# A change to a kernel

A Trainium2 kernel in raw Bass. Each change is traced through the code before it is run; then its result is given, and at the end why.

## The inputs

From the reference program:

~~~python
kernel_name = 'mk_recurrent_d1_jaxref_r8_d548a4'
~~~

The reference program's inputs, by name, type and shape:

~~~text
L0_attn_X: float32 [4, 1024, 128]
L0_attn_Wq: float32 [128, 1024]
L0_attn_Wk: float32 [128, 1024]
L0_attn_Wv: float32 [128, 1024]
L0_attn_Wpost: float32 [1024, 128]
L0_ffn_weight: float32 [128, 128]
L0_ffn_bias: float32 [128]
~~~

## The kernel

This version passes the check below. Parts that the changes do not touch are left out, as marked.

~~~python
from contextlib import ExitStack
import concourse.bass as bass
from concourse import mybir
def gated_attention_kernel(nc, x, wq, wk, wv, wpost, ffn_w, ffn_b, ident_in, neg_eye_in, out):
    F32, F32R = mybir.dt.float32, mybir.dt.float32r
    ALU, ACT, AX = mybir.AluOpType, mybir.ActivationFunctionType, mybir.AxisListType
    P = 128
    B, S, D = x.shape
    HD = wq.shape[1]
    DH = 64
    HP = HD // (2 * DH)
    NP = B * HP
    NT = B * S // P
    KT = S // P
    HALF = 512
    NS = 2 * NP
    QT = HALF // P
    NB = S // P
    QBK = 4
    LN_EPS, Q_EPS, Q_MAX, QB = 1e-5, 1e-30, 7.5, 32
    xn_d = nc.dram_tensor("xn_scratch", (NT, P, D), F32, kind="Internal").ap()
    gate_d = nc.dram_tensor("gate_scratch", (NT, P, D), F32, kind="Internal").ap()
    att_d = nc.dram_tensor("att_scratch", (NP, P, S), F32, kind="Internal").ap()
    x_t = x.rearrange("b (t p) d -> p (b t) d", p=P)
    out_t = out.rearrange("b (t p) d -> p (b t) d", p=P)
    xn_t = xn_d.rearrange("t p d -> p t d")
    gate_t = gate_d.rearrange("t p d -> p t d")
    def extras(s, r):
        n, half = s // 2, s % 2
        before, behind = [], []
        if half == 0:
            if n + 1 < NP and r < 2:
                before.append(("qk"[r], n + 1, 0))
                behind.append(("qk"[r], n + 1, 1))
            if r == 2 and n > 0:
                behind.append(("turn_x", n - 1))
            if r == 3 and n > 0:
                before.append(("ffn", n - 1))
        else:
            if n + 1 < NP and r == 0:
                before.append(("v", n + 1, 0))
                behind.append(("v", n + 1, 1))
            if r == 1 and n == 0:
                before.append(("w",))
            if r == 1 and n % HP in (4, 5) and n // HP + 1 < B:
                behind.append(("x", n // HP + 1, n % HP - 4))
        if r == 2 - half and s > 0:
            before.append(("den", s - 1))
        if r == 2 and half == 1:
            before.append(("quant", n))
        if r == 3 and s + 1 < NS:
            behind.append(("turn", s + 1))
        return before, behind
    FILLS = [("v", 0, 0), ("v", 0, 1), ("turn", 0)]
# ... lines 55 to 61 left out
    own = [slice(0, DH), slice(DH, P)]
    halves = (slice(0, HALF), slice(HALF, S))
    with ExitStack() as ctx:
        sb = lambda n, s, d=F32: ctx.enter_context(nc.sbuf_tensor(n, s, d))
        sem = lambda n: ctx.enter_context(nc.semaphore(n))
        w_q, w_k, w_v = (sb(f"w_{n}", [P, HD]) for n in "qkv")
        xT = [sb(f"xTs{b}", [P, S]) for b in range(B)]
        q_hi, q_lo, k_hi, k_lo = ([sb(f"{n}{z}", [P, S], F32R) for z in (0, 1)] for n in ("q_hi", "q_lo", "k_hi", "k_lo"))
        max_rows = [sb(f"max_rows{z}", [P, HALF], F32R) for z in (0, 1)]
        ones_r = sb("ones_r", [P, P], F32R)
        vals = [sb(f"vals{z}", [P, KT, P]) for z in (0, 1)]
        probs = [sb(f"probs{k}", [P, 2, HALF]) for k in range(KT)]
        prob_sum = [sb(f"prob_sum{z}", [P, 2, HALF]) for z in (0, 1)]
        raw = [sb(f"raw{z}", [P, HALF]) for z in (0, 1)]
        inv = [sb(f"inv_sum{z}", [P, HALF]) for z in (0, 1)]
        att = [sb(f"att{z}", [P, HALF]) for z in (0, 1)]
        half_maxes = sb("half_maxes", [P, 2, QT, 2])
        maxes = sb("maxes", [P, 2, DH])
        ident = sb("ident2", [P, P])
        ones = sb("ones", [P, DH])
        neg_eye = sb("neg_eye", [P, QT])
        x_in = sb("x_in", [P, NB, D])
        squares = sb("squares", [P, NB, D])
        xn = [sb(f"xn{b}", [P, NB, D]) for b in range(B)]
# ... lines 86 to 93 left out
        ffn_wT = sb("ffn_wT", [P, D])
        quant_T = sb("quant_T", [P, D])
        bias = sb("bias", [P, D])
        gate = [sb(f"gate{z}", [P, D]) for z in (0, 1)]
        scores = [ctx.enter_context(nc.psum_tensor(f"scores{u}", [P, 2, HALF], F32)) for u in (0, 1)]
        acc = ctx.enter_context(nc.psum_tensor("acc", [P, HALF], F32))
        peaks = ctx.enter_context(nc.psum_tensor("peaks", [P, 2, HALF], F32))
        extra = ctx.enter_context(nc.psum_tensor("extra", [P, HALF], F32))
# ... lines 102 to 104 left out
        x0_loaded = [sem(f"x0_loaded{k}") for k in (0, 1)]
        summed, means_ready, squared, centred = sem("summed"), sem("means_ready"), sem("squared"), sem("centred")
        var_summed, var_ready, root_ready = sem("var_summed"), sem("var_ready"), sem("root_ready")
        inverse_ready, refined, xn_ready, ln_saved = sem("inverse_ready"), sem("refined"), sem("xn_ready"), sem("ln_saved")
        block_maxima, block_scales, block_inverses = sem("block_maxima"), sem("block_scales"), sem("block_inverses")
        xT_ready = sem("xT_ready")
        blocks_step, unscaled, quant_step, w_quantised = sem("blocks_step"), sem("unscaled"), sem("quant_step"), sem("w_quantised")
        gate_stored = [sem(f"gate_stored{z}") for z in (0, 1)]
        consts_set = sem("consts_set")
        first_filled = sem("first_filled")
        extra_filled, extra_read = sem("extra_filled"), sem("extra_read")
# ... lines 116 to 118 left out
        scores_ready, probs_ready, probs_summed = sem("scores_ready"), sem("probs_ready"), sem("probs_summed")
        pv_done, acc_read = sem("pv_done"), sem("acc_read")
        inverted, normalised = sem("inverted"), sem("normalised")
        stored = [sem(f"stored{z}") for z in (0, 1)]
        block = ctx.enter_context(nc.Block())
        N_SET = 5
        first = {("x", 0, 0): scores[0][:, 0, :], ("q", 0, 0): acc[:, :], ("k", 0, 0): extra[:, :],
                 ("x", 0, 1): scores[0][:, 1, :], ("q", 0, 1): scores[1][:, 0, :], ("k", 0, 1): scores[1][:, 1, :]}
        FIRST = list(first)
        FIRST_PEAKS = (0, 2, 4, 6, 1, 3, 5, 7)
        parts = [(0, 0, NB // 2), (0, NB // 2, NB // 2)] + [(b, 0, NB) for b in range(1, B)]
        def part_of(b, k):
            return k if b == 0 else b + 1
        def high_number(use):
            name, n, half = use
            return 4 * n + 1 + ("qk".index(name) + 2 * half if n == 0 else 2 * "qk".index(name) + half)
        def above(eng, s, value):
            if value > 0:
                eng.wait_ge(s, value)
        def is_filled(eng, use):
            if use in first:
                eng.wait_ge(first_filled, FIRST.index(use) + 1)
            else:
                eng.wait_ge(extra_filled, fill_number[use] + 1)
        def bank(use):
            return first.get(use, extra[:, :])
        def is_read(eng, use):
            eng.wait_ge(extra_read, number[use] + 1)
        @block.sync
        def _(sp):
            def load_x(b):
                sp.dma_start(x_in[:, :, :], x[b].rearrange("(t p) d -> p t d", p=P)).then_inc(x_loaded, 16)
            def save_xn(b):
                sp.wait_ge(xn_ready, 2 * b + 2)
                sp.dma_start(xn_d[b * NB:(b + 1) * NB, :, :].rearrange("t p d -> p t d"), xn[b][:, :, :]).then_inc(ln_saved, 16)
            for k in (0, 1):
                ts = slice(k * NB // 2, (k + 1) * NB // 2)
                sp.dma_start(x_in[:, ts, :], x[0].rearrange("(t p) d -> p t d", p=P)[:, ts, :]).then_inc(x0_loaded[k], 16)
            for w, src in ((w_q, wq), (w_k, wk), (w_v, wv)):
                sp.dma_start(w[:, 0:P], src[:, 0:P]).then_inc(w0_loaded, 16)
            sp.dma_start(ffn_in[:, :], ffn_w).then_inc(ffn_w_loaded, 16)
            sp.dma_start(ident[:, :], ident_in).then_inc(ident_loaded, 16)
            for w, src in ((w_q, wq), (w_k, wk), (w_v, wv)):
                sp.dma_start(w[:, P:HD], src[:, P:HD]).then_inc(w_loaded, 16)
            sp.dma_start(neg_eye[:, :], neg_eye_in).then_inc(consts_loaded, 16)
            sp.dma_start(bias[:, :], ffn_b.rearrange("(a d) -> a d", a=1).broadcast_to([P, D])).then_inc(consts_loaded, 16)
            save_xn(0)
            load_x(1)
            def store_gate(t):
                is_read(sp, ("ffn", t))
                sp.dma_start(gate_d[t, :, :], gate[t % 2][:, :]).then_inc(gate_stored[t % 2], 16)
            def store_att(s):
                sp.wait_ge(normalised, s + 1)
                sp.dma_start(att_d[s // 2, :, halves[s % 2]], att[s % 2][:, :]).then_inc(stored[s % 2], 16)
            for s in range(NS):
                n, half = s // 2, s % 2
                if half == 1 and n % HP == 4 and n // HP + 1 < B:
                    save_xn(n // HP + 1)
                    if n // HP + 2 < B:
                        load_x(n // HP + 2)
                if s > 1:
                    store_att(s - 2)
                if half == 0 and n > 0:
                    store_gate(n - 1)
            store_att(NS - 2)
            store_att(NS - 1)
            store_gate(NP - 1)
            for z in (0, 1):
                sp.wait_ge(stored[z], 16 * NP)
                sp.wait_ge(gate_stored[z], 16 * NP // 2)
            sp.wait_ge(ln_saved, 16 * B)
        @block.tensor
        def _(pe):
            mm = nc.tensor.matmul
            col = [(0, 0), (0, DH)]
            row = [(0, 0), (DH, 0)]
            def fill(use):
                if use in first:
                    return first[use], first_filled
                above(pe, extra_read, number[use])
                return extra[:, :], extra_filled
            def has_xT(b, half):
                if b == 0:
                    pe.wait_ge(xT_ready, half + 1)
                else:
                    is_read(pe, ("x", b, 1))
            def project(use):
                name, n, half = use
                z, at = n % 2, (n % HP) * P
                w, filled = fill(use)
                pe.wait_ge(w_loaded if n > 0 else w0_loaded, 48)
                has_xT(n // HP, half)
                weights = w_q if name == "q" else w_k
                for h in (0, 1):
                    last = mm(w[own[h], :], weights[:, at + h * DH:at + (h + 1) * DH], xT[n // HP][:, halves[half]],
                              start=True, stop=True, tile_position=col[h])
                last.then_inc(filled, 1)
            def project_v(use):
                _, n, half = use
                at = (n % HP) * P
                w, filled = fill(use)
                pe.wait_ge(w_loaded if n > 0 else w0_loaded, 48)
                has_xT(n // HP, 1)
                for t in range(QT):
# ... lines 223 to 241 left out
            def turn(use):
                w, filled = fill(use)
                pe.wait_ge(maxima_ready, use[1] + 1)
                for h in (0, 1):
                    last = mm(w[own[h], 0:P], maxes[:, h, :], ident[:, :], start=True, stop=True, tile_position=col[h])
                last.then_inc(filled, 1)
# ... lines 248 to 254 left out
            def ffn(use):
                w, filled = fill(use)
                is_read(pe, ("turn_x", use[1]))
                mm(w[:, 0:D], quant_T[:, :], ffn_wT[:, :], start=True, stop=True).then_inc(filled, 1)
            def run(use):
                kind = use[0]
                if kind in ("q", "k"):
                    project(use)
                elif kind == "v":
                    project_v(use)
                elif kind == "x":
                    transpose_x(use)
                elif kind == "den":
                    sums(use)
                elif kind == "turn":
                    turn(use)
                elif kind == "turn_x":
                    turn_square(use, quant[use[1] % 2][:, :])
                elif kind == "quant":
                    pass
                elif kind == "w":
                    turn_square(use, ffn_wq[:, :])
                else:
                    ffn(use)
# ... lines 279 to 306 left out
            def weigh(s, j):
                if j == 0:
                    above(pe, acc_read, s)
                    is_read(pe, ("v", s // 2, 1))
                pe.wait_ge(probs_ready, 8 * s + j + 1)
                for h in (0, 1):
                    last = mm(acc[own[h], :], vals[(s // 2) % 2][:, j, own[h]], probs[j][:, h, :],
                              start=(j == 0), stop=(j == KT - 1), tile_position=col[h])
                last.then_inc(pv_done, 1)
# ... lines 316 to 359 left out
                        run(use)
            weigh(NS - 1, 6)
            weigh(NS - 1, 7)
            for use in (("den", NS - 1), ("turn_x", NP - 1), ("ffn", NP - 1)):
                run(use)
        @block.scalar
        def _(act):
            sa = nc.scalar
            def negate_means(p):
                b, t0, nt = parts[p]
                act.wait_ge(summed, p + 1)
                sa.activation(stats[:, 5, b, t0:t0 + nt], stats[:, 0, b, t0:t0 + nt], ACT.Copy, scale=-1.0 / D).then_inc(means_ready, 1)
            def centre(p):
                b, t0, nt = parts[p]
                act.wait_ge(means_ready, p + 1)
                for t in range(t0, t0 + nt):
                    last = sa.activation(x_in[:, t, :], x_in[:, t, :], ACT.Identity, bias=stats[:, 5, b, t:t + 1])
                last.then_inc(centred, 1)
            def square(p):
                b, t0, nt = parts[p]
                act.wait_ge(centred, p + 1)
                sa.activation(squares[:, t0:t0 + nt, :], x_in[:, t0:t0 + nt, :], ACT.Square).then_inc(squared, 1)
            def root(p):
                b, t0, nt = parts[p]
                act.wait_ge(var_summed, p + 1)
                var = stats[:, 1, b, t0:t0 + nt]
                sa.activation(var, var, ACT.Identity, scale=1.0 / D, bias=eps[:, :]).then_inc(var_ready, 1)
                act.wait_ge(var_ready, p + 1)
                sa.activation(stats[:, 2, b, t0:t0 + nt], var, ACT.Sqrt).then_inc(root_ready, 1)
            def scale_rows(b, part):
                act.wait_ge(refined, 4 * part_of(b, 0) + 4)
                for t in range(4 * part, 4 * part + 4):
                    last = sa.activation(xn[b][:, t, :], x_in[:, t, :], ACT.Copy, scale=stats[:, 3, b, t:t + 1])
                last.then_inc(xn_ready, 1)
            def unscale(t):
                act.wait_ge(block_inverses, t // NB + 1)
                act.wait_ge(extra_read, number["quant", t])
                for c in range(QBK):
                    last = sa.activation(extra[:, 2 * P + c * QB:2 * P + (c + 1) * QB], xn[t // NB][:, t % NB, c * QB:(c + 1) * QB],
                                         ACT.Copy, scale=blk_inv[:, t, c:c + 1])
                last.then_inc(unscaled, 1)
            def copy_xT(use):
                _, b, half = use
                is_filled(act, use)
                sa.copy(xT[b][:, halves[half]], bank(use)).then_inc(xT_ready, 1)
            def copy_xT_later(use):
                _, b, half = use
                is_filled(act, use)
                sa.copy(xT[b][:, halves[half]], bank(use)).then_inc(extra_read, 1)
            def high(use):
                name, n, half = use
                is_filled(act, use)
                dst = (q_hi if name == "q" else k_hi)[n % 2]
                sa.copy(dst[:, halves[half]], bank(use)).then_inc(highs_ready, 1)
            def copy_v(use):
                _, n, half = use
                is_filled(act, use)
                sa.copy(vals[n % 2][:, half * QT:(half + 1) * QT, :].rearrange("p t e -> p (t e)"), bank(use)).then_inc(extra_read, 1)
            def copy_sums(s):
                above(act, normalised, s - 1)
                is_filled(act, ("den", s))
                sa.copy(inv[s % 2][:, :], extra[:, :]).then_inc(extra_read, 1)
            def copy_square(use, dst):
                is_filled(act, use)
                sa.copy(dst[:, :], extra[:, 0:P]).then_inc(extra_read, 1)
            def copy_acc(s):
                act.wait_ge(pv_done, 8 * s + 8)
                above(act, normalised, s - 1)
                sa.copy(raw[s % 2][:, :], acc[:, :]).then_inc(acc_read, 1)
            def exps(s, j):
                act.wait_ge(scores_ready, 8 * s + j + 1)
                if s > 0:
                    act.wait_ge(pv_done, 8 * (s - 1) + j + 1)
                    act.wait_ge(probs_summed, 7 * (s - 1) + max(1, j))
                sa.activation(probs[j][:, :, :], scores[j % 2][:, :, :], ACT.Exp, scale=DH ** -0.5).then_inc(probs_ready, 1)
# ... lines 435 to 447 left out
            for s in range(NS):
# ... lines 449 to 451 left out
                for r in range(4):
# ... lines 453 to 479 left out
                            copy_square(("turn_x", n - 1), quant_T)
                    if half == 1 and r == 1:
                        unscale(n)
                    if later < B:
                        if half == 0 and r == 3 and n % HP == 2:
                            negate_means(part_of(later, 0))
                            centre(part_of(later, 0))
# ... lines 487 to 490 left out
                        if half == 1 and r > 1 and n % HP == 3:
                            scale_rows(later, r - 2)
            copy_acc(NS - 1)
            copy_sums(NS - 1)
            copy_square(("turn_x", NP - 1), quant_T)
        @block.gpsimd
        def _(pool):
            gp = nc.gpsimd
            gp.memset(ones[:, :], 1.0).then_inc(consts_set, 1)
            gp.memset(ones_r[:, :].bitcast(F32), 1.0).then_inc(consts_set, 1)
            gp.memset(maxes[:, :, :], 0.0).then_inc(consts_set, 1)
            gp.memset(exponent[:, :].bitcast(mybir.dt.int32), 0x7F800000).then_inc(consts_set, 1)
            gp.memset(eps[:, :], LN_EPS).then_inc(consts_set, 1)
            def normalise(s):
                pool.wait_ge(inverted, 4 * s + 4)
                pool.wait_ge(acc_read, s + 1)
                above(pool, stored[s % 2], 16 * (s // 2))
                gp.tensor_tensor(att[s % 2][:, :], raw[s % 2][:, :], inv[s % 2][:, :], ALU.mult).then_inc(normalised, 1)
            def refine(p):
                b, t0, nt = parts[p]
                var, r, t = (stats[:, k, b, t0:t0 + nt] for k in (1, 3, 4))
                pool.wait_ge(inverse_ready, p + 1)
                gp.tensor_tensor(t, r, r, ALU.mult).then_inc(refined, 1)
                pool.wait_ge(refined, 4 * p + 1)
                gp.tensor_tensor(t, t, var, ALU.mult).then_inc(refined, 1)
                pool.wait_ge(refined, 4 * p + 2)
                gp.tensor_scalar(t, t, -0.5, 1.5, ALU.mult, ALU.add).then_inc(refined, 1)
                pool.wait_ge(refined, 4 * p + 3)
                gp.tensor_tensor(r, r, t, ALU.mult).then_inc(refined, 1)
            def floor_blocks(b):
                blocks = blk_max[:, b * NB:(b + 1) * NB, :]
                pool.wait_ge(block_maxima, b + 1)
                gp.tensor_scalar(blocks, blocks, 1.0 / Q_MAX, Q_EPS, ALU.mult, ALU.max).then_inc(block_scales, 1)
            refine(0)
            refine(1)
            for s in range(NS):
                later = s // 2 // HP + 1
                for j in range(1, KT):
                    if s == 0 and j == 7:
                        floor_blocks(0)
                    if later < B and s % 2 == 1:
                        if s // 2 % HP == 3 and j == 5:
                            refine(part_of(later, 0))
                        if s // 2 % HP == 4 and j == 7:
                            floor_blocks(later)
                    pool.wait_ge(probs_ready, 8 * s + j + 1)
                    if j == 1 and s > 1:
                        is_filled(pool, ("den", s - 2))
                    if j > 1:
                        pool.wait_ge(probs_summed, 7 * s + j - 1)
                    before = probs[0] if j == 1 else prob_sum[s % 2]
                    gp.tensor_tensor(prob_sum[s % 2][:, :, :], before[:, :, :], probs[j][:, :, :], ALU.add).then_inc(probs_summed, 1)
                    if j == 5 and s > 1:
                        normalise(s - 2)
            normalise(NS - 2)
            normalise(NS - 1)
        @block.vector
        def _(dve):
# ... lines 549 to 556 left out
            def sum_squares(p):
                b, t0, nt = parts[p]
                dve.wait_ge(squared, p + 1)
                v.tensor_reduce(stats[:, 1, b, t0:t0 + nt], squares[:, t0:t0 + nt, :], AX.X, ALU.add).then_inc(var_summed, 1)
            def invert_root(p):
                b, t0, nt = parts[p]
                dve.wait_ge(root_ready, p + 1)
                v.reciprocal(stats[:, 3, b, t0:t0 + nt], stats[:, 2, b, t0:t0 + nt]).then_inc(inverse_ready, 1)
            def centre_first(p):
                _, t0, nt = parts[p]
                rows = x_in[:, t0:t0 + nt, :]
                dve.wait_ge(means_ready, p + 1)
                v.tensor_tensor(rows, rows, stats[:, 5, 0, t0:t0 + nt].unsqueeze(2).broadcast_to([P, nt, D]), ALU.add).then_inc(centred, 1)
            def scale_first(p):
                _, t0, nt = parts[p]
                dve.wait_ge(refined, 4 * p + 4)
                v.tensor_tensor(xn[0][:, t0:t0 + nt, :], x_in[:, t0:t0 + nt, :],
                                stats[:, 3, 0, t0:t0 + nt].unsqueeze(2).broadcast_to([P, nt, D]), ALU.mult).then_inc(xn_ready, 1)
            def block_max(b):
                dve.wait_ge(xn_ready, 2 * b + 2)
                v.tensor_reduce(blk_max[:, b * NB:(b + 1) * NB, :].rearrange("p t c -> p (t c)"),
                                xn[b][:, :, :].rearrange("p t (c q) -> p (t c) q", q=QB), AX.X, ALU.max,
                                apply_absolute_value=True).then_inc(block_maxima, 1)
            def block_inverse(b):
                ts = slice(b * NB, (b + 1) * NB)
                dve.wait_ge(block_scales, b + 1)
                v.reciprocal(blk_inv[:, ts, :], blk_max[:, ts, :]).then_inc(block_inverses, 1)
            n_blocks = [0]
            def block_step(ins):
                n_blocks[0] += 1
                ins.then_inc(blocks_step, 1)
                dve.wait_ge(blocks_step, n_blocks[0])
            def blocks_w():
                dve.wait_ge(ffn_w_loaded, 16)
                block_step(v.tensor_reduce(blk_max[:, NT, :], ffn_in[:, :].rearrange("p (c q) -> p c q", q=QB), AX.X, ALU.max,
                                           apply_absolute_value=True))
                block_step(v.tensor_scalar(blk_max[:, NT, :], blk_max[:, NT, :], 1.0 / Q_MAX, Q_EPS, ALU.mult, ALU.max))
                block_step(v.reciprocal(blk_inv[:, NT, :], blk_max[:, NT, :]))
            def quantise(before, part, src, dst, q, g, tile, done_sem):
# ... lines 596 to 599 left out
                def step(ins):
                    ins.then_inc(quant_step, 1)
                    done[0] = done[0] + 1
                    dve.wait_ge(quant_step, done[0])
                h, f = (t[:, :] for t in tmp)
                BIG = 1.5 * 2.0 ** 24
# ... lines 606 to 612 left out
                else:
# ... lines 614 to 616 left out
                    step(v.scalar_tensor_tensor(g, q, -2.0, f, ALU.mult, ALU.add))
                    v.tensor_tensor(blocked(dst), blocked(g), spread(blk_max), ALU.mult).then_inc(done_sem, 1)
            def quantise_tile(t, part):
                if part == 0:
                    dve.wait_ge(unscaled, t + 1)
                quantise(9 + 8 * t, part, None, quant[t % 2][:, :], extra[:, 2 * P:3 * P], extra[:, 3 * P:4 * P],
                         t, extra_read)
            def gate_argument(t):
                is_filled(dve, ("ffn", t))
                above(dve, gate_stored[t % 2], 16 * (t // 2))
                v.tensor_tensor(gate[t % 2][:, :], extra[:, 0:D], bias[:, :], ALU.add).then_inc(extra_read, 1)
            def low(use):
                name, n, half = use
                z, cols = n % 2, halves[half]
                dve.wait_ge(highs_ready, high_number(use))
                hi, lo = (q_hi, q_lo) if name == "q" else (k_hi, k_lo)
                v.tensor_tensor(lo[z][:, cols], bank(use), hi[z][:, cols], ALU.subtract
                                ).then_inc(lows_ready if use in first else extra_read, 1)
            def reduce_peaks(s, f):
                dve.wait_ge(peaks_filled, 8 * s + f + 1)
                v.tensor_reduce(half_maxes[:, :, f // 2, f % 2], peaks[:, :, :], AX.X, ALU.max).then_inc(peaks_read, 1)
            def join_maxima(s):
                dve.wait_ge(peaks_read, 8 * s + 8)
                v.tensor_reduce(maxes[:, :, 0:QT], half_maxes[:, :, :, :], AX.X, ALU.max).then_inc(maxima_ready, 1)
            def spread_rows(s):
                is_filled(dve, ("turn", s))
                v.tensor_tensor(max_rows[s % 2][:, :].rearrange("r (k p) -> r k p", k=QT),
                                extra[:, 0:P].unsqueeze(1).broadcast_to([P, QT, P]),
                                neg_eye[:, :].unsqueeze(2).broadcast_to([P, QT, P]), ALU.mult).then_inc(extra_read, 1)
            def invert(s, c):
                if c == 0:
                    is_read(dve, ("den", s))
                cols = slice(c * P, (c + 1) * P)
                v.reciprocal(inv[s % 2][:, cols], inv[s % 2][:, cols]).then_inc(inverted, 1)
            def first_reduce(i):
                f = FIRST_PEAKS[i]
                dve.wait_ge(peaks_filled, i + 1)
                v.tensor_reduce(half_maxes[:, :, f // 2, f % 2], (peaks if i % 2 == 0 else scores[0])[:, :, :], AX.X, ALU.max
                                ).then_inc(peaks_read, 1)
# ... lines 656 to 719 left out
                    if r == 3 and next_step:
                        join_maxima(s + 1)
                        spread_rows(s + 1)
            for s in (NS - 2, NS - 1):
                for c in range(4):
                    invert(s, c)
            gate_argument(NP - 1)
    with ExitStack() as ctx:
        sb = lambda n, s, d=F32: ctx.enter_context(nc.sbuf_tensor(n, s, d))
        sem = lambda n: ctx.enter_context(nc.semaphore(n))
        TC = HALF // P
        NC = NT // TC
        NL = 4
        HL = HP // NL
        assert S == 2 * HALF
        att_in = [sb(f"att_in{z}", [P, HP, HALF]) for z in (0, 1)]
        gel = [sb(f"gelu{z}", [P, HP, HALF]) for z in (0, 1)]
        wp = sb("wp", [P, HP, D])
        gate_in, gate_out = sb("gate_in", [P, NT, D]), sb("gate_out", [P, NT, D])
        xs, xns, os = ([sb(f"{n}{z}", [P, TC, D]) for z in (0, 1)] for n in ("x_res", "xn_res", "res"))
        pp = [ctx.enter_context(nc.psum_tensor(f"post{z}", [P, HALF], F32)) for z in (0, 1)]
        wp_loaded, gate_loaded, gate_done = sem("wp_loaded"), sem("gate_loaded"), sem("gate_done")
        att_loaded = [[sem(f"att_loaded{z}{k}") for k in range(NL)] for z in (0, 1)]
        rest_loaded = [sem(f"rest_loaded{z}") for z in (0, 1)]
        gelu_done, post_done, result_done = sem("gelu_done"), sem("post_done"), sem("result_done")
        res_step = sem("res_step")
        written = [sem(f"written{z}") for z in (0, 1)]
        block = ctx.enter_context(nc.Block())
        @block.sync
        def _(sp):
            sp.dma_start(gate_in[:, :, :], gate_t).then_inc(gate_loaded, 16)
            for c in range(NC):
                z, i = c % 2, c // 2
                for k in range(NL):
                    if c > 1:
                        sp.wait_ge(gelu_done, c * NL + (k + 1 - 2 * NL))
                    sp.dma_start(att_in[z][:, k * HL:(k + 1) * HL, :],
                                 att_d[i * HP + k * HL:i * HP + (k + 1) * HL, :, z * HALF:(z + 1) * HALF].rearrange("h p s -> p h s")
                                 ).then_inc(att_loaded[z][k], 16)
                if c == 0:
                    sp.dma_start(wp[:, :, :], wpost.rearrange("(h p) d -> p h d", p=P)).then_inc(wp_loaded, 16)
                if c > 1:
                    sp.wait_ge(result_done, c - 1)
                for dst, src in ((xs, x_t), (xns, xn_t)):
                    sp.dma_start(dst[z][:, :, :], src[:, c * TC:(c + 1) * TC, :]).then_inc(rest_loaded[z], 16)
        @block.scalar
        def _(act):
            act.wait_ge(gate_loaded, 16)
            nc.scalar.activation(gate_out[:, :, :], gate_in[:, :, :], ACT.Silu).then_inc(gate_done, 1)
            for c in range(NC):
                z, i = c % 2, c // 2
                if c > 1:
                    act.wait_ge(post_done, c - 1)
                for k in range(NL):
                    act.wait_ge(att_loaded[z][k], i * 16 + 16)
                    hs = slice(k * HL, (k + 1) * HL)
                    nc.scalar.activation(gel[z][:, hs, :], att_in[z][:, hs, :], ACT.Gelu).then_inc(gelu_done, 1)
        @block.tensor
        def _(pe):
            pe.wait_ge(wp_loaded, 16)
            for c in range(NC):
                z = c % 2
                pe.wait_ge(gelu_done, c * NL + NL)
                if c > 1:
                    pe.wait_ge(result_done, c - 1)
                for t in range(TC):
                    for h in range(HP):
                        last = nc.tensor.matmul(pp[z][:, t * D:(t + 1) * D], gel[z][:, h, t * P:(t + 1) * P], wp[:, h, :],
                                                start=(h == 0), stop=(h == HP - 1))
                last.then_inc(post_done, 1)
        @block.vector
        def _(dve):
            v = nc.vector
            dve.wait_ge(gate_done, 1)
            for c in range(NC):
                z, i = c % 2, c // 2
                dve.wait_ge(post_done, c + 1)
                dve.wait_ge(rest_loaded[z], i * 32 + 32)
                if c > 1:
                    dve.wait_ge(written[z], i * 16)
                o = os[z][:, :, :]
                v.tensor_tensor(o, pp[z][:, :].rearrange("p (t d) -> p t d", d=D), xns[z][:, :, :], ALU.add).then_inc(res_step, 1)
                dve.wait_ge(res_step, c * 2 + 1)
                v.tensor_tensor(o, o, gate_out[:, c * TC:(c + 1) * TC, :], ALU.mult).then_inc(res_step, 1)
                dve.wait_ge(res_step, c * 2 + 2)
                v.tensor_tensor(o, o, xs[z][:, :, :], ALU.add).then_inc(result_done, 1)
        @block.gpsimd
        def _(pool):
            for c in range(NC):
                z = c % 2
                pool.wait_ge(result_done, c + 1)
                pool.dma_start(out_t[:, c * TC:(c + 1) * TC, :], os[z][:, :, :]).then_inc(written[z], 16)
            for z in (0, 1):
                pool.wait_ge(written[z], 16 * NC // 2)
_INS = ["L0_attn_X", "L0_attn_Wq", "L0_attn_Wk", "L0_attn_Wv", "L0_attn_Wpost", "L0_ffn_weight", "L0_ffn_bias"]
def kernel(**inputs):
    import numpy as np
    import concourse.bacc as bacc
    from concourse.bass_utils import run_bass_kernel_spmd
    nc = bacc.Bacc("TRN2", target_bir_lowering=False, num_devices=1)
    arrays, args = {}, []
    def add(name, a):
        arrays[name] = a
        args.append(nc.dram_tensor(name, a.shape, mybir.dt.from_np(a.dtype), kind="ExternalInput").ap())
    for name in _INS:
        add(f"in_{name}", np.ascontiguousarray(inputs[name]))
    add("identity", np.eye(128, dtype=np.float32))
    add("neg_identity", -np.tile(np.eye(64, 4, dtype=np.float32), (2, 1)))
    out = nc.dram_tensor("out_dram", inputs["L0_attn_X"].shape, mybir.dt.float32, kind="ExternalOutput").ap()
    gated_attention_kernel(nc, *args, out)
    r = run_bass_kernel_spmd(nc, [arrays], core_ids=[0])
    return r.results[0]["out_dram"]
~~~

## The check

Each version is built for the chip and then run in the instruction-level simulator with its race detector on. The run must end, and the outputs must be finite and agree with the reference within bounds. A version can fail by a data race, a semaphore race, a deadlock, NaN or inf, wrong values, a read of memory that it has not written, or a refusal by the build. The simulator fills memory that was never written with NaN and refuses most reads of bytes that still belong to an earlier tile.

## Change 1, to the kernel above

~~~diff
--- before.py
+++ after.py
@@ -18,13 +18,9 @@
     NB = S // P
     QBK = 4
     LN_EPS, Q_EPS, Q_MAX, QB = 1e-5, 1e-30, 7.5, 32
-    xn_d = nc.dram_tensor("xn_scratch", (NT, P, D), F32, kind="Internal").ap()
-    gate_d = nc.dram_tensor("gate_scratch", (NT, P, D), F32, kind="Internal").ap()
     att_d = nc.dram_tensor("att_scratch", (NP, P, S), F32, kind="Internal").ap()
     x_t = x.rearrange("b (t p) d -> p (b t) d", p=P)
     out_t = out.rearrange("b (t p) d -> p (b t) d", p=P)
-    xn_t = xn_d.rearrange("t p d -> p t d")
-    gate_t = gate_d.rearrange("t p d -> p t d")
     def extras(s, r):
         n, half = s // 2, s % 2
         before, behind = [], []
@@ -66,15 +62,21 @@
         sem = lambda n: ctx.enter_context(nc.semaphore(n))
         w_q, w_k, w_v = (sb(f"w_{n}", [P, HD]) for n in "qkv")
         xT = [sb(f"xTs{b}", [P, S]) for b in range(B)]
-        q_hi, q_lo, k_hi, k_lo = ([sb(f"{n}{z}", [P, S], F32R) for z in (0, 1)] for n in ("q_hi", "q_lo", "k_hi", "k_lo"))
-        max_rows = [sb(f"max_rows{z}", [P, HALF], F32R) for z in (0, 1)]
+        with ExitStack() as rounded:
+            sbr = lambda n, s: rounded.enter_context(nc.sbuf_tensor(n, s, F32R))
+            q_hi, q_lo = ([sbr(f"{n}{z}", [P, S]) for z in (0, 1)] for n in ("q_hi", "q_lo"))
+            k_hi, k_lo = ([sbr(f"{n}{z}", [P, S]) for z in (0, 1)] for n in ("k_hi", "k_lo"))
+            max_rows = [sbr(f"max_rows{z}", [P, HALF]) for z in (0, 1)]
+        q_hi_back, q_lo_back, k_hi_back = ([sb(f"{n}_back{z}", [P, S]) for z in (0, 1)] for n in ("q_hi", "q_lo", "k_hi"))
+        k_lo_back = [sb(f"k_lo_back{z}", [P, S]) for z in (0, 1)]
+        rows_back = [sb(f"rows_back{z}", [P, HALF]) for z in (0, 1)]
         ones_r = sb("ones_r", [P, P], F32R)
         vals = [sb(f"vals{z}", [P, KT, P]) for z in (0, 1)]
         probs = [sb(f"probs{k}", [P, 2, HALF]) for k in range(KT)]
         prob_sum = [sb(f"prob_sum{z}", [P, 2, HALF]) for z in (0, 1)]
         raw = [sb(f"raw{z}", [P, HALF]) for z in (0, 1)]
         inv = [sb(f"inv_sum{z}", [P, HALF]) for z in (0, 1)]
-        att = [sb(f"att{z}", [P, HALF]) for z in (0, 1)]
+        att = [sb(f"att{k}", [P, S]) for k in range(HP)]
         half_maxes = sb("half_maxes", [P, 2, QT, 2])
         maxes = sb("maxes", [P, 2, DH])
         ident = sb("ident2", [P, P])
@@ -94,7 +96,17 @@
         ffn_wT = sb("ffn_wT", [P, D])
         quant_T = sb("quant_T", [P, D])
         bias = sb("bias", [P, D])
-        gate = [sb(f"gate{z}", [P, D]) for z in (0, 1)]
+        gate = sb("gate", [P, NT, D])
+        flat = lambda a: a[:, :, :].rearrange("p a b -> p (a b)")
+        back = [flat(x_in), flat(squares), xT[0][:, :], xT[1][:, :], xT[2][:, :], xT[3][:, :], w_q[:, :], w_k[:, :],
+                q_hi_back[0][:, :], q_lo_back[0][:, :], k_hi_back[0][:, :], k_lo_back[0][:, :],
+                flat(vals[0]), q_hi_back[1][:, :], q_lo_back[1][:, :], k_hi_back[1][:, :]]
+        back += [flat(probs[k]) for k in range(KT)]
+        home = back + [att[k][:, :] for k in range(HP)]
+        wp = w_v[:, :].rearrange("p (h d) -> p h d", d=D)
+        x_back = [rows_back[0][:, :], rows_back[1][:, :], k_lo_back[1][:, 0:HALF], k_lo_back[1][:, HALF:S], raw[0][:, :], inv[0][:, :], raw[1][:, :], inv[1][:, :]]
+        TC = HALF // P
+        NC = NT // TC
         scores = [ctx.enter_context(nc.psum_tensor(f"scores{u}", [P, 2, HALF], F32)) for u in (0, 1)]
         acc = ctx.enter_context(nc.psum_tensor("acc", [P, HALF], F32))
         peaks = ctx.enter_context(nc.psum_tensor("peaks", [P, 2, HALF], F32))
@@ -105,11 +117,14 @@
         x0_loaded = [sem(f"x0_loaded{k}") for k in (0, 1)]
         summed, means_ready, squared, centred = sem("summed"), sem("means_ready"), sem("squared"), sem("centred")
         var_summed, var_ready, root_ready = sem("var_summed"), sem("var_ready"), sem("root_ready")
-        inverse_ready, refined, xn_ready, ln_saved = sem("inverse_ready"), sem("refined"), sem("xn_ready"), sem("ln_saved")
+        inverse_ready, refined, xn_ready = sem("inverse_ready"), sem("refined"), sem("xn_ready")
         block_maxima, block_scales, block_inverses = sem("block_maxima"), sem("block_scales"), sem("block_inverses")
         xT_ready = sem("xT_ready")
         blocks_step, unscaled, quant_step, w_quantised = sem("blocks_step"), sem("unscaled"), sem("quant_step"), sem("w_quantised")
-        gate_stored = [sem(f"gate_stored{z}") for z in (0, 1)]
+        att_loaded = [sem(f"att_loaded{k}") for k in range(NP - HP)]
+        x_loaded_back = [sem(f"x_loaded_back{c}") for c in range(NC)]
+        wp_loaded, gated, gelu_done = sem("wp_loaded"), sem("gated"), sem("gelu_done")
+        post_done, post_read, res_step, result_done, written = (sem(k) for k in ("post_done", "post_read", "res_step", "result_done", "written"))
         consts_set = sem("consts_set")
         first_filled = sem("first_filled")
         extra_filled, extra_read = sem("extra_filled"), sem("extra_read")
@@ -119,7 +134,7 @@
         scores_ready, probs_ready, probs_summed = sem("scores_ready"), sem("probs_ready"), sem("probs_summed")
         pv_done, acc_read = sem("pv_done"), sem("acc_read")
         inverted, normalised = sem("inverted"), sem("normalised")
-        stored = [sem(f"stored{z}") for z in (0, 1)]
+        stored = [sem(f"stored{k}") for k in range(HP)]
         block = ctx.enter_context(nc.Block())
         N_SET = 5
         first = {("x", 0, 0): scores[0][:, 0, :], ("q", 0, 0): acc[:, :], ("k", 0, 0): extra[:, :],
@@ -148,9 +163,6 @@
         def _(sp):
             def load_x(b):
                 sp.dma_start(x_in[:, :, :], x[b].rearrange("(t p) d -> p t d", p=P)).then_inc(x_loaded, 16)
-            def save_xn(b):
-                sp.wait_ge(xn_ready, 2 * b + 2)
-                sp.dma_start(xn_d[b * NB:(b + 1) * NB, :, :].rearrange("t p d -> p t d"), xn[b][:, :, :]).then_inc(ln_saved, 16)
             for k in (0, 1):
                 ts = slice(k * NB // 2, (k + 1) * NB // 2)
                 sp.dma_start(x_in[:, ts, :], x[0].rearrange("(t p) d -> p t d", p=P)[:, ts, :]).then_inc(x0_loaded[k], 16)
@@ -162,31 +174,52 @@
                 sp.dma_start(w[:, P:HD], src[:, P:HD]).then_inc(w_loaded, 16)
             sp.dma_start(neg_eye[:, :], neg_eye_in).then_inc(consts_loaded, 16)
             sp.dma_start(bias[:, :], ffn_b.rearrange("(a d) -> a d", a=1).broadcast_to([P, D])).then_inc(consts_loaded, 16)
-            save_xn(0)
-            load_x(1)
-            def store_gate(t):
-                is_read(sp, ("ffn", t))
-                sp.dma_start(gate_d[t, :, :], gate[t % 2][:, :]).then_inc(gate_stored[t % 2], 16)
+            def load_next_x(b):
+                sp.wait_ge(xn_ready, 2 * b)
+                load_x(b)
             def store_att(s):
+                p, cols = s // 2, halves[s % 2]
                 sp.wait_ge(normalised, s + 1)
-                sp.dma_start(att_d[s // 2, :, halves[s % 2]], att[s % 2][:, :]).then_inc(stored[s % 2], 16)
-            for s in range(NS):
+                sp.dma_start(att_d[p, :, cols], att[p % HP][:, cols]).then_inc(stored[p % HP], 16)
+            def load_att(p):
+                sp.dma_start(home[p], att_d[p, :, :]).then_inc(att_loaded[p], 16)
+            def load_x_back(c):
+                sp.dma_start(x_back[c].rearrange("p (t d) -> p t d", d=D), x_t[:, c * TC:(c + 1) * TC, :]).then_inc(x_loaded_back[c], 16)
+            load_next_x(1)
+            for s in range(2, 2 * (NP - HP) + 2):
                 n, half = s // 2, s % 2
-                if half == 1 and n % HP == 4 and n // HP + 1 < B:
-                    save_xn(n // HP + 1)
-                    if n // HP + 2 < B:
-                        load_x(n // HP + 2)
-                if s > 1:
-                    store_att(s - 2)
-                if half == 0 and n > 0:
-                    store_gate(n - 1)
-            store_att(NS - 2)
-            store_att(NS - 1)
-            store_gate(NP - 1)
-            for z in (0, 1):
-                sp.wait_ge(stored[z], 16 * NP)
-                sp.wait_ge(gate_stored[z], 16 * NP // 2)
-            sp.wait_ge(ln_saved, 16 * B)
+                if half == 1 and n % HP == 4 and n // HP + 2 < B:
+                    load_next_x(n // HP + 2)
+                store_att(s - 2)
+            for k in range(HP):
+                sp.wait_ge(stored[k], 32 * (B - 1))
+            is_filled(sp, ("v", NP - 1, 1))
+            sp.wait_ge(var_summed, part_of(B - 1, 0) + 1)
+            for p in range(HP):
+                load_att(p)
+            sp.dma_start(wp, wpost.rearrange("(h p) d -> p h d", p=P)).then_inc(wp_loaded, 16)
+            sp.wait_ge(scores_ready, KT * (NS - 2))
+            sp.wait_ge(pv_done, KT * (NS - 2))
+            for p in range(HP, HP + 5):
+                load_att(p)
+            sp.wait_ge(scores_ready, KT * NS)
+            for c in (0, 1):
+                load_x_back(c)
+            for p in range(HP + 5, 2 * HP):
+                load_att(p)
+            sp.wait_ge(pv_done, KT * NS)
+            sp.wait_ge(probs_summed, (KT - 1) * NS)
+            for p in range(2 * HP, 3 * HP):
+                load_att(p)
+            for c in (2, 3):
+                load_x_back(c)
+            sp.wait_ge(normalised, NS)
+            for c in range(4, NC):
+                load_x_back(c)
+            for c in range(NC):
+                sp.wait_ge(result_done, c + 1)
+                sp.dma_start(out_t[:, c * TC:(c + 1) * TC, :], xn[c // 2][:, c % 2 * TC:(c % 2 + 1) * TC, :]).then_inc(written, 16)
+            sp.wait_ge(written, 16 * NC)
         @block.tensor
         def _(pe):
             mm = nc.tensor.matmul
@@ -360,8 +393,29 @@
                         run(use)
             weigh(NS - 1, 6)
             weigh(NS - 1, 7)
+            def post(p, half):
+                b, h = p // HP, p % HP
+                for t in range(TC):
+                    for i in (0, 1):
+                        tokens = half * HALF + t * P + i * DH
+                        last = mm(scores[b % 2][own[i], half, t * D:(t + 1) * D], home[p][:, tokens:tokens + DH], wp[:, h, :],
+                                  start=(h == 0 and t == 0), stop=(h == HP - 1 and t == TC - 1), tile_position=col[i])
+                if h == HP - 1:
+                    last.then_inc(post_done, 1)
+            pe.wait_ge(wp_loaded, 16)
+            pe.wait_ge(probs_ready, KT * NS)
+            for p in range(HP):
+                pe.wait_ge(gelu_done, p + 1)
+                for half in (0, 1):
+                    post(p, half)
             for use in (("den", NS - 1), ("turn_x", NP - 1), ("ffn", NP - 1)):
                 run(use)
+            for b in range(1, B):
+                for half in (0, 1):
+                    above(pe, post_read, 2 * b + half - 3)
+                    for p in range(b * HP, (b + 1) * HP):
+                        pe.wait_ge(gelu_done, p + 1)
+                        post(p, half)
         @block.scalar
         def _(act):
             sa = nc.scalar
@@ -398,6 +452,16 @@
                     last = sa.activation(extra[:, 2 * P + c * QB:2 * P + (c + 1) * QB], xn[t // NB][:, t % NB, c * QB:(c + 1) * QB],
                                          ACT.Copy, scale=blk_inv[:, t, c:c + 1])
                 last.then_inc(unscaled, 1)
+            def gates(b):
+                for t in range(b * NB, (b + 1) * NB):
+                    is_read(act, ("ffn", t))
+                sa.activation(gate[:, b * NB:(b + 1) * NB, :], gate[:, b * NB:(b + 1) * NB, :], ACT.Silu).then_inc(gated, 1)
+            def gelu(p):
+                if p < NP - HP:
+                    act.wait_ge(att_loaded[p], 16)
+                else:
+                    act.wait_ge(normalised, 2 * p + 2)
+                sa.activation(home[p], home[p], ACT.Gelu).then_inc(gelu_done, 1)
             def copy_xT(use):
                 _, b, half = use
                 is_filled(act, use)
@@ -480,6 +544,8 @@
                             copy_square(("turn_x", n - 1), quant_T)
                     if half == 1 and r == 1:
                         unscale(n)
+                    if half == 0 and r == 3 and n % HP == 1 and n > 1:
+                        gates(n // HP - 1)
                     if later < B:
                         if half == 0 and r == 3 and n % HP == 2:
                             negate_means(part_of(later, 0))
@@ -491,8 +557,15 @@
                         if half == 1 and r > 1 and n % HP == 3:
                             scale_rows(later, r - 2)
             copy_acc(NS - 1)
+            for p in range(HP):
+                gelu(p)
             copy_sums(NS - 1)
             copy_square(("turn_x", NP - 1), quant_T)
+            for p in range(HP, 2 * HP):
+                gelu(p)
+            gates(B - 1)
+            for p in range(2 * HP, NP):
+                gelu(p)
         @block.gpsimd
         def _(pool):
             gp = nc.gpsimd
@@ -504,8 +577,9 @@
             def normalise(s):
                 pool.wait_ge(inverted, 4 * s + 4)
                 pool.wait_ge(acc_read, s + 1)
-                above(pool, stored[s % 2], 16 * (s // 2))
-                gp.tensor_tensor(att[s % 2][:, :], raw[s % 2][:, :], inv[s % 2][:, :], ALU.mult).then_inc(normalised, 1)
+                p = s // 2
+                above(pool, stored[p % HP], 32 * (p // HP))
+                gp.tensor_tensor(att[p % HP][:, halves[s % 2]], raw[s % 2][:, :], inv[s % 2][:, :], ALU.mult).then_inc(normalised, 1)
             def refine(p):
                 b, t0, nt = parts[p]
                 var, r, t = (stats[:, k, b, t0:t0 + nt] for k in (1, 3, 4))
@@ -623,8 +697,7 @@
                          t, extra_read)
             def gate_argument(t):
                 is_filled(dve, ("ffn", t))
-                above(dve, gate_stored[t % 2], 16 * (t // 2))
-                v.tensor_tensor(gate[t % 2][:, :], extra[:, 0:D], bias[:, :], ALU.add).then_inc(extra_read, 1)
+                v.tensor_tensor(gate[:, t, :], extra[:, 0:D], bias[:, :], ALU.add).then_inc(extra_read, 1)
             def low(use):
                 name, n, half = use
                 z, cols = n % 2, halves[half]
@@ -720,97 +793,27 @@
                     if r == 3 and next_step:
                         join_maxima(s + 1)
                         spread_rows(s + 1)
-            for s in (NS - 2, NS - 1):
-                for c in range(4):
-                    invert(s, c)
+            def result(c):
+                b, half = c // 2, c % 2
+                rows = xn[b][:, half * TC:(half + 1) * TC, :]
+                as_rows = lambda a: a.rearrange("p (t d) -> p t d", d=D)
+                dve.wait_ge(post_done, c + 1)
+                v.tensor_tensor(rows, as_rows(scores[b % 2][:, half, :]), rows, ALU.add).then_inc(post_read, 1)
+                dve.wait_ge(post_read, c + 1)
+                dve.wait_ge(gated, b + 1)
+                v.tensor_tensor(rows, rows, gate[:, c * TC:(c + 1) * TC, :], ALU.mult).then_inc(res_step, 1)
+                dve.wait_ge(res_step, c + 1)
+                dve.wait_ge(x_loaded_back[c], 16)
+                v.tensor_tensor(rows, rows, as_rows(x_back[c]), ALU.add).then_inc(result_done, 1)
+            for c in range(4):
+                invert(NS - 2, c)
+            for c in (0, 1):
+                result(c)
+            for c in range(4):
+                invert(NS - 1, c)
             gate_argument(NP - 1)
-    with ExitStack() as ctx:
-        sb = lambda n, s, d=F32: ctx.enter_context(nc.sbuf_tensor(n, s, d))
-        sem = lambda n: ctx.enter_context(nc.semaphore(n))
-        TC = HALF // P
-        NC = NT // TC
-        NL = 4
-        HL = HP // NL
-        assert S == 2 * HALF
-        att_in = [sb(f"att_in{z}", [P, HP, HALF]) for z in (0, 1)]
-        gel = [sb(f"gelu{z}", [P, HP, HALF]) for z in (0, 1)]
-        wp = sb("wp", [P, HP, D])
-        gate_in, gate_out = sb("gate_in", [P, NT, D]), sb("gate_out", [P, NT, D])
-        xs, xns, os = ([sb(f"{n}{z}", [P, TC, D]) for z in (0, 1)] for n in ("x_res", "xn_res", "res"))
-        pp = [ctx.enter_context(nc.psum_tensor(f"post{z}", [P, HALF], F32)) for z in (0, 1)]
-        wp_loaded, gate_loaded, gate_done = sem("wp_loaded"), sem("gate_loaded"), sem("gate_done")
-        att_loaded = [[sem(f"att_loaded{z}{k}") for k in range(NL)] for z in (0, 1)]
-        rest_loaded = [sem(f"rest_loaded{z}") for z in (0, 1)]
-        gelu_done, post_done, result_done = sem("gelu_done"), sem("post_done"), sem("result_done")
-        res_step = sem("res_step")
-        written = [sem(f"written{z}") for z in (0, 1)]
-        block = ctx.enter_context(nc.Block())
-        @block.sync
-        def _(sp):
-            sp.dma_start(gate_in[:, :, :], gate_t).then_inc(gate_loaded, 16)
-            for c in range(NC):
-                z, i = c % 2, c // 2
-                for k in range(NL):
-                    if c > 1:
-                        sp.wait_ge(gelu_done, c * NL + (k + 1 - 2 * NL))
-                    sp.dma_start(att_in[z][:, k * HL:(k + 1) * HL, :],
-                                 att_d[i * HP + k * HL:i * HP + (k + 1) * HL, :, z * HALF:(z + 1) * HALF].rearrange("h p s -> p h s")
-                                 ).then_inc(att_loaded[z][k], 16)
-                if c == 0:
-                    sp.dma_start(wp[:, :, :], wpost.rearrange("(h p) d -> p h d", p=P)).then_inc(wp_loaded, 16)
-                if c > 1:
-                    sp.wait_ge(result_done, c - 1)
-                for dst, src in ((xs, x_t), (xns, xn_t)):
-                    sp.dma_start(dst[z][:, :, :], src[:, c * TC:(c + 1) * TC, :]).then_inc(rest_loaded[z], 16)
-        @block.scalar
-        def _(act):
-            act.wait_ge(gate_loaded, 16)
-            nc.scalar.activation(gate_out[:, :, :], gate_in[:, :, :], ACT.Silu).then_inc(gate_done, 1)
-            for c in range(NC):
-                z, i = c % 2, c // 2
-                if c > 1:
-                    act.wait_ge(post_done, c - 1)
-                for k in range(NL):
-                    act.wait_ge(att_loaded[z][k], i * 16 + 16)
-                    hs = slice(k * HL, (k + 1) * HL)
-                    nc.scalar.activation(gel[z][:, hs, :], att_in[z][:, hs, :], ACT.Gelu).then_inc(gelu_done, 1)
-        @block.tensor
-        def _(pe):
-            pe.wait_ge(wp_loaded, 16)
-            for c in range(NC):
-                z = c % 2
-                pe.wait_ge(gelu_done, c * NL + NL)
-                if c > 1:
-                    pe.wait_ge(result_done, c - 1)
-                for t in range(TC):
-                    for h in range(HP):
-                        last = nc.tensor.matmul(pp[z][:, t * D:(t + 1) * D], gel[z][:, h, t * P:(t + 1) * P], wp[:, h, :],
-                                                start=(h == 0), stop=(h == HP - 1))
-                last.then_inc(post_done, 1)
-        @block.vector
-        def _(dve):
-            v = nc.vector
-            dve.wait_ge(gate_done, 1)
-            for c in range(NC):
-                z, i = c % 2, c // 2
-                dve.wait_ge(post_done, c + 1)
-                dve.wait_ge(rest_loaded[z], i * 32 + 32)
-                if c > 1:
-                    dve.wait_ge(written[z], i * 16)
-                o = os[z][:, :, :]
-                v.tensor_tensor(o, pp[z][:, :].rearrange("p (t d) -> p t d", d=D), xns[z][:, :, :], ALU.add).then_inc(res_step, 1)
-                dve.wait_ge(res_step, c * 2 + 1)
-                v.tensor_tensor(o, o, gate_out[:, c * TC:(c + 1) * TC, :], ALU.mult).then_inc(res_step, 1)
-                dve.wait_ge(res_step, c * 2 + 2)
-                v.tensor_tensor(o, o, xs[z][:, :, :], ALU.add).then_inc(result_done, 1)
-        @block.gpsimd
-        def _(pool):
-            for c in range(NC):
-                z = c % 2
-                pool.wait_ge(result_done, c + 1)
-                pool.dma_start(out_t[:, c * TC:(c + 1) * TC, :], os[z][:, :, :]).then_inc(written[z], 16)
-            for z in (0, 1):
-                pool.wait_ge(written[z], 16 * NC // 2)
+            for c in range(2, NC):
+                result(c)
 _INS = ["L0_attn_X", "L0_attn_Wq", "L0_attn_Wk", "L0_attn_Wv", "L0_attn_Wpost", "L0_ffn_weight", "L0_ffn_bias"]
 def kernel(**inputs):
     import numpy as np
~~~

### Trace

1. Hunks, in order.
 - The DRAM scratch `xn_d`, `gate_d` and their views go; `att_d` stays.
 - The F32R tensors `q_hi, q_lo, k_hi, k_lo, max_rows` move to an inner stack `rounded` that closes at once. F32 tensors `*_back` follow. `att` becomes 8 x [P, S].
 - `gate` becomes [P, NT, D]. New views: `back`, `home`, `wp` over `w_v`, `x_back`.
 - Semaphores: `ln_saved` and `gate_stored` go. New are `att_loaded[24]`, `x_loaded_back[8]`, `wp_loaded`, `gated`, `gelu_done`, `post_done`, `post_read`, `res_step`, `result_done`, `written`. `stored` has 8 entries.
 - SP: saves removed, loads back into `home`/`x_back` added, output stores added.
 - PE: `post` into `scores`. ACT: `gates`, `gelu`. Pool: new `att` indexing. DVE: `gate[:, t, :]`, `result`.
 - The second stack with its block goes.

2. Shapes. The literal `xT[0..3]` and eight `x_back` entries go with B=4, S=1024, D=128, HD=1024, so HP=8, NP=32, NS=64, NT=32, NC=8. `back` has 16+8=24 entries and `home` has 32. Each flattened view is 1024 wide: `x_in` 8x128, `vals` 8x128, `probs` 2x512. `wp` is 8x128 over 1024 columns. All fit.

3. Is the aliasing exact? The first allocations are q_hi0,1, q_lo0,1, k_hi0,1, k_lo0,1 (4 KiB each), then max_rows0,1 (2 KiB each). The second set is in the same order with the same sizes. If the closed stack returns its space, each `_back` lies on its namesake; if not, there is no overlap but 36 KiB more. The generators are unpacked at once, so no allocation is late.

4. Space, in KiB: w 12, xT 16, rounded set 36, ones_r 0.5, vals 8, probs 32, prob_sum 8, raw and inv 8, att 32, small constants 1.3, x_in and squares 8, xn 16, ffn_wT/quant_T/bias 1.5, gate 16. The sum is about 195. The left-out declarations (`stats`, `blk_max`, `blk_inv`, `quant`, `ffn_in`, `ffn_wq`, `tmp`, `exponent`) look like about 5 by use, giving roughly 200. The Trainium skill's SBUF page gives about 208 usable. It fits, though the left-out lines keep this an estimate.

5. Input reloads. `load_next_x(1)` waits `xn_ready >= 2`, which both `scale_first` calls supply. At n=4, half 1, `load_next_x(2)` waits 4, which is `scale_rows(1, 0/1)` at n=3; at n=12, b=3 waits 6. At n=20 the condition 4<4 is false. These are the thresholds that `save_xn` carried, so its removal drops no wait.

6. `att` stores. The SP loop runs s=2..49 and so stores s=0..47, p=0..23. `stored[k]` receives 32 per pair. `normalise(16)` (p=8) waits 32, both halves of p=0. `normalise(17)` waits 32 again, already observed by Pool, while store 16 may raise it to 48. `normalise(32)` waits 64. p=24..31 waits 96. Each threshold is the whole sum issued so far when it matters, so two DMAs sharing the semaphore cannot meet it partially. SP then waits `stored[k] >= 96` before reading `att_d`, which orders the DRAM read after the write.

7. First reload group: p=0..7 into x_in, squares, xT0..3, w_q, w_k, then `wp` into w_v. Could PE still read these? SP waits for `("v", 31, 1)` filled. `extras` puts q and k of 31 at s=60 and v at s=61, and matmuls complete in program order, so every projection has finished. `x_in`: ACT's `scale_rows(3, ...)` runs at n=19, before `copy_xT_later` for batch 3, which `has_xT` needed. `squares`: `var_summed >= part_of(3,0)+1 = 5`, with exactly 5 parts. Closed by `sp.wait_ge(var_summed, ...)`.

8. Second group, p=8..12: q_hi0, q_lo0, k_hi0, k_lo0, vals0. `scores_ready >= 496` covers s=61, the last half of n=30, the last even n. `pv_done >= 496` covers vals0. DVE's `low` reads of the highs precede the scores that need the lows. PE's peak matmuls for s=61 feed `turn`, which precedes its scores (`score` is partly left out). No n=32 writes these again.

9. Third group: after `scores_ready >= 512`, x_back 0 and 1 go to max_rows 0 and 1, and p=13..15 to q_hi1, q_lo1, k_hi1. Then `pv_done >= 512` and `probs_summed >= 448` free probs0..7 from PE and Pool for p=16..23. k_lo1 takes x_back 2 and 3. `normalised >= 64` frees raw and inv for x_back 4..7. Every last reader has its own wait.

10. Does the tail cycle? PE: weigh(63,7), `wp_loaded`, `probs_ready >= 512`, posts p=0..7, then den 63, turn_x 31, ffn 31. ACT: `copy_acc(63)` needs `normalised >= 62`, supplied by Pool at s=63, j=5. Then gelu 0..7 needs loads issued after s=61. `copy_sums(63)` needs den 63, which PE reaches after gelu 7: satisfied. DVE: invert(62), result(0), result(1), then invert(63). result(0) needs `post_done` 1, `gated` 1 and `x_loaded_back[0]`, none dependent on invert(63). gate_argument(31) follows, then ACT's `gates(3)` after gelu 15. SP's final wait on `normalised` 64 needs invert(63), which needs result(1), whose x_back was already issued. No cycle.

11. Gates. n=9, 17, 25 run `gates(0)`, `gates(1)`, `gates(2)`; `gates(3)` is in the tail. Each waits for all eight `ffn` reads, hence DVE's writes of `gate[:, t, :]`. At n=9 the latest needed is ffn 7, run at n=8.

12. PSUM in `post`. Output is `scores[b % 2][own[i], half, t*D:...]`, one 2 KiB bank per half. `start` is true only for h=0, t=0. Would t=1..3 accumulate stale scores? The Trainium skill's PSUM page says the first matmul clears bits over the whole bank on the written quadrants; i=0 clears quadrants 0-1, i=1 clears 2-3. At h=0, t=1 the bits are clear and it overwrites; h=1..7 adds. All old score readers ended by `probs_ready` 512.

13. Bank reuse: chunk c reuses the bank of c-4 and waits `post_read >= c-3`: c=4 waits 1, c=5 waits 2, c=7 waits 4. b=1 uses scores1 with a non-positive threshold, so no wait, and it is free. DVE reads one bank after its `post_done`, while PE works in another, so no collision. `post_done` rises in c order: at p=7 half 0 then 1, and thereafter per half.

14. Values. Token `half*512 + t*128 + i*64 + m` lands at partition i*64+m, tile t, matching `x_t` and `xn[b][:, half*TC+t]`. `result` forms (post + xn) * gate + x, the old order. The three steps are fenced by `post_read`, `res_step` and `x_loaded_back`. Only one operand is PSUM, on DVE. Two of xn's other readers, unscale and the transposes, precede the gelus on ACT and the posts on PE. p=24..31 gelu waits `normalised >= 2p+2`, both halves.

15. Output: `result_done >= c+1` precedes each store, and `written >= 128` is the total of 8 stores.

16. No fault follows from the printed lines. The riskiest access is SP's overwrite of live-looking buffers, especially w_v/xT at s=61, closed by `is_filled(sp, ("v", NP - 1, 1))`. Remaining doubt sits in the closed stack's handles, the left-out SBUF sizes and left-out readers. The forecast is a pass.

Verdict before the run: it passes the check (chance of passing: 83 in 100).

### Result

The version passed the check. It also gave the right result on a Trainium2 chip.

## Why change 1 passed

A near version failed with a semaphore race:

~~~text
SemaphoreRace: Pool (I-14616) waits for semaphore $182 stored0 >= 16, which can be met by SP (I-67) (incremented it to 16) and also by SP (I-97) (incremented it to 128): on hardware the wait may pass after either.
~~~

From that version to this one:

~~~diff
--- before.py
+++ after.py
@@ -135,5 +135,5 @@
         pv_done, acc_read = sem("pv_done"), sem("acc_read")
         inverted, normalised = sem("inverted"), sem("normalised")
-        stored = [sem(f"stored{z}") for z in (0, 1)]
+        stored = [sem(f"stored{k}") for k in range(HP)]
         block = ctx.enter_context(nc.Block())
         N_SET = 5
@@ -181,5 +181,5 @@
                 p, cols = s // 2, halves[s % 2]
                 sp.wait_ge(normalised, s + 1)
-                sp.dma_start(att_d[p, :, cols], att[p % HP][:, cols]).then_inc(stored[s % 2], 16)
+                sp.dma_start(att_d[p, :, cols], att[p % HP][:, cols]).then_inc(stored[p % HP], 16)
             def load_att(p):
                 sp.dma_start(home[p], att_d[p, :, :]).then_inc(att_loaded[p], 16)
@@ -192,6 +192,6 @@
                     load_next_x(n // HP + 2)
                 store_att(s - 2)
-            for z in (0, 1):
-                sp.wait_ge(stored[z], 16 * (NP - HP))
+            for k in range(HP):
+                sp.wait_ge(stored[k], 32 * (B - 1))
             is_filled(sp, ("v", NP - 1, 1))
             sp.wait_ge(var_summed, part_of(B - 1, 0) + 1)
@@ -400,5 +400,5 @@
                         tokens = half * HALF + t * P + i * DH
                         last = mm(scores[b % 2][own[i], half, t * D:(t + 1) * D], home[p][:, tokens:tokens + DH], wp[:, h, :],
-                                  start=(h == 0), stop=(h == HP - 1), tile_position=col[i])
+                                  start=(h == 0 and t == 0), stop=(h == HP - 1 and t == TC - 1), tile_position=col[i])
                 if h == HP - 1:
                     last.then_inc(post_done, 1)
@@ -579,5 +579,5 @@
                 pool.wait_ge(acc_read, s + 1)
                 p = s // 2
-                above(pool, stored[s % 2], 16 * (p - HP + 1))
+                above(pool, stored[p % HP], 32 * (p // HP))
                 gp.tensor_tensor(att[p % HP][:, halves[s % 2]], raw[s % 2][:, :], inv[s % 2][:, :], ALU.mult).then_inc(normalised, 1)
             def refine(p):
~~~

The easiest place to break is Pool's overwrite of `att[p % HP]` while SP may still be storing its old contents to DRAM. In the passing version `store_att` increments `stored[p % HP]`, and Pool waits with `above(pool, stored[p % HP], 32 * (p // HP))`.

For `normalise(16)`, p = 8 and the threshold on `stored[0]` is 32. Only the stores for s = 0 and s = 1 have been issued on it, so 32 is their full sum. For p = 16 it is 64, the full sum of four stores. `normalise(17)` repeats the threshold 32 that Pool has already seen met, so a rise to 48 does no harm.

The near version kept one semaphore per half and waited `16 * (p - HP + 1)`. For s = 16 that is 16 on `stored0`, while the eight even stores s = 0 to 14 bring it to 128. The message names exactly those values, 16 and 128; I-67 is likely the store of s = 0 and I-97 that of s = 14.

The rule is in the message, and the Trainium skill's DMA page agrees: DMAs in flight that share a semaphore can fill a partial threshold together, and completion is not FIFO. Pool could then overwrite an `att` tile still being read. The diff also changes `start=` in `post`, which the message does not concern: with `start=(h == 0)` each later `t` would clear the bits of the earlier columns in the bank, and their h = 0 partial sums would be lost. Step 12 covers that line. The near version on a chip: not run.

The trace in hindsight. Step 6 decided it: it found every `stored` threshold equal to the full sum issued when it matters, where the near message reports a wait that a later, unordered increment can also meet.

Step 5 is false in "so its removal drops no wait". The old loop also ran `save_xn(3)` at n = 20, which waited for `xn_ready` 8, and the end waited for `ln_saved` 64. Neither wait remains; the largest `xn_ready` wait on SP is now 6. The saves that needed them are gone too, and the later overwrite of `x_in` is ordered through `is_filled(sp, ("v", NP - 1, 1))`.

Step 3 left open whether the closed stack returns its space. The build answers it: without the return, the printed tensors alone would need about 195 + 36 = 231 KiB, more than the 208 usable, so the space is returned. Step 4 guessed the left-out sizes, and the build settles that they fit. Steps 7 and 8 leaned on partly left-out readers; the simulator reported no race.

To carry over. When a ring of buffers stored by DMA grows, check that every increment of its semaphore that a reuse wait does not count is ordered after that wait or after the increments it counts; a wait for the full sum of all DMAs issued so far meets this when each later DMA is so ordered, as here through `store_att`'s wait for `normalised`, a partial count of several in flight does not.
